# Transformer block: conditioned normalisation, causal attention, block-quantised gated feed-forward

A Trainium2 kernel in raw Bass, and a series of changes to it. Each change is traced through the code, then its result is given.

The kernel runs four phases one after the other: `setup_phase` quantises and transposes the feed-forward weights and computes the modulation `mod`, `qkv_phase` projects normalised groups of 512 tokens, `attention_phase` works on quads of four heads, and `ffn_phase` streams tiles of 128 tokens. Each phase is a block with one program per engine, and semaphore counts order the engines; `Chain` adds a wait after each DVE step whose result the next step reads. Queries and keys are split into three bf16 parts, written to DRAM and reloaded by `load_quad` as six stacked product terms in `q_in` and `k_in`, which rotate through three places. Three further rows carry the negated row maxima on the query side and ones on the key side. PSUM is one tensor of eight banks, `banks`, which the phases divide among their products.

## The inputs

The reference program's inputs, by name, type and shape:

~~~text
L0_attn_x: float32 [2, 2048, 256]
L0_attn_w_attn: float32 [256, 768]
L0_attn_b_attn: float32 [768]
L0_attn_w_proj: float32 [256, 256]
L0_attn_b_proj: float32 [256]
L0_ffn_w_gate: float32 [704, 256]
L0_ffn_w_up: float32 [704, 256]
L0_ffn_w_down: float32 [256, 704]
L0_c: float32 [2, 256]
L0_wmod: float32 [256, 1536]
~~~

## The kernel

This version passes the check below. Parts that the changes do not touch are left out, as marked.

~~~python
from contextlib import ExitStack
import concourse.bass as bass
from concourse import mybir
F32 = mybir.dt.float32
BF16 = mybir.dt.bfloat16
U32 = mybir.dt.uint32
ALU = mybir.AluOpType
ACT = mybir.ActivationFunctionType
AX = mybir.AxisListType
P = 128
B, T, C = 2, 2048, 256
H = 16
HD = C // H
I = 704
QB = 16
NT = T // P
GT = 512
NG = T // GT
CT = C // P
QUAD = 4
NQUAD = B * H // QUAD
QC = QUAD * HD
EPS = 1e-5
NEG = -3.0e38
IW = [P] * (I // P) + [I % P]
WR = 88
WA = I // WR
TERMS = [(0, 0), (0, 1), (1, 0), (1, 1), (0, 2), (2, 0)]
KR = HD * len(TERMS)
KRM = KR + 3
BUFS = 3
DOWN = 2.0 ** -22
TIES_DOWN = DOWN * (1.0 - 2.0 ** -21)
BELOW = 1.0 - 2.0 ** -16
def need(eng, sem, value):
    if isinstance(value, int) and value < 1:
        return
    eng.wait_ge(sem, value)
def wait_apart(eng, sem, value, passed):
    if isinstance(value, int):
        return need(eng, sem, value)
    eng.wait_ge(sem, value)
    eng.sem_inc(passed, 1)
class Chain:
    def __init__(self, eng, sem, base=0):
        self.eng, self.sem, self.base, self.n = eng, sem, base, 0
    def __call__(self, ins, passed=None):
        ins.then_inc(self.sem, 1)
        self.n += 1
        if passed is not None:
            wait_apart(self.eng, self.sem, self.base + self.n, passed)
        else:
            self.eng.wait_ge(self.sem, self.base + self.n)
def block_kernel(nc, x, w_attn, b_attn, w_proj, b_proj, w_gate, w_up, w_down, c, wmod, out):
    qs_dram = nc.dram_tensor("q_parts", [3, B * C, T], BF16, kind="Internal").ap()
    ks_dram = nc.dram_tensor("k_parts", [3, B * C, T], BF16, kind="Internal").ap()
    v_dram = nc.dram_tensor("v_quads", [NQUAD, T, QC], F32, kind="Internal").ap()
    y_dram = nc.dram_tensor("y_quads", [NQUAD, T, QC], F32, kind="Internal").ap()
    neg_dram = nc.dram_tensor("neg_rows_dram", [NG, 3, QUAD, GT // P, P], BF16, kind="Internal").ap()
    with ExitStack() as keep:
        def sb(name, shape, dt=F32):
            return keep.enter_context(nc.sbuf_tensor(name, shape, dt))
        kept = dict(
            identf=sb("identf", [P, P]), identb=sb("identb", [P, P], BF16),
            mask_q=sb("mask_q", [P, P], BF16),
            mod=sb("mod", [P, B, 6, C]),
            wproj=sb("wproj", [P, CT, C]), bproj=sb("bproj", [P, C]),
            wgT=sb("wgT", [P, CT, I]), wuT=sb("wuT", [P, CT, I]), wdT=sb("wdT", [P, len(IW), C]),
            nhalf=sb("nhalf", [P, 4]),
            wa=sb("wa", [P, CT, 3 * C]), bqk=sb("bqk", [P, 2 * CT]), bv_row=sb("bv_row", [1, C]),
            xg=sb("xg", [P, B, GT // P, C]),
            w_in=keep.enter_context(nc.semaphore("w_in")),
            x_in=[keep.enter_context(nc.semaphore(f"x_in{b}")) for b in range(B)],
            qk_in=[keep.enter_context(nc.semaphore(f"qk_in{j}")) for j in range(2)],
            banks=keep.enter_context(nc.psum_tensor("banks", [P, 8, 512], F32)),
        )
        setup_phase(nc, kept, x, w_attn, b_attn, w_proj, b_proj, w_gate, w_up, w_down, c, wmod)
        with ExitStack() as ring:
            kept["q_in"] = ring.enter_context(nc.sbuf_tensor("q_in", [KRM, BUFS * QUAD, T], BF16))
            kept["k_in"] = ring.enter_context(nc.sbuf_tensor("k_in", [KRM, BUFS * QUAD, T], BF16))
            qkv_phase(nc, kept, x, qs_dram, ks_dram, v_dram)
            attention_phase(nc, kept, qs_dram, ks_dram, v_dram, y_dram, neg_dram)
        ffn_phase(nc, kept, x, y_dram, out)
def quant_scale(dve, chain, src, tiles, nb):
    chain(dve.tensor_reduce(tiles["am"][:, 0:nb], src.rearrange("p (a b) -> p a b", b=QB), AX.X, ALU.max,
                            apply_absolute_value=True))
    chain(dve.tensor_scalar(tiles["am"][:, 0:nb], tiles["am"][:, 0:nb], 1.0 / 6.0, 1e-12, ALU.mult, ALU.max))
    chain(dve.tensor_scalar(tiles["back"][:, 0:nb], tiles["am"][:, 0:nb], -1.0 / DOWN, None, ALU.mult))
    return dve.reciprocal(tiles["inv"][:, 0:nb], tiles["am"][:, 0:nb])
def quant_normalise(pool, src, tiles, nb):
    return pool.tensor_tensor(tiles["xn"][:, 0:nb * QB].rearrange("p (a b) -> p a b", b=QB),
                              src.rearrange("p (a b) -> p a b", b=QB),
                              tiles["inv"][:, 0:nb].unsqueeze(2).to_broadcast([src.shape[0], nb, QB]), ALU.mult)
def quant_magic(act, tiles, n):
    act.activation(tiles["big"][:, 0:n], tiles["xn"][:, 0:n], ACT.Abs, scale=BELOW)
    return act.activation(tiles["xk"][:, 0:n], tiles["xn"][:, 0:n], ACT.Copy, scale=TIES_DOWN)
def quant_round(dve, chain, tiles, n):
    big, xk = tiles["big"][:, 0:n], tiles["xk"][:, 0:n]
    chain(dve.scalar_tensor_tensor(out=xk, in0=big, scalar=1.5, in1=xk, op0=ALU.max, op1=ALU.add))
    return dve.scalar_tensor_tensor(out=xk, in0=big, scalar=1.5, in1=xk, op0=ALU.max, op1=ALU.subtract)
def quant_back(pool, dst, tiles, nb):
    return pool.tensor_tensor(dst.rearrange("p (a b) -> p a b", b=QB),
                              tiles["xk"][:, 0:nb * QB].rearrange("p (a b) -> p a b", b=QB),
                              tiles["back"][:, 0:nb].unsqueeze(2).to_broadcast([dst.shape[0], nb, QB]), ALU.mult)
class Rows:
    def __init__(self, tiles, rows):
        self.tiles, self.rows = tiles, rows
    def __getitem__(self, name):
        return self.tiles[name][0:self.rows, :]
def load_x(eng, kept, x, i, b):
    eng.dma_start(kept["xg"][:, b, :, :], x[b, bass.ds(i * GT, GT), :].rearrange("(t p) c -> p t c", p=P))\
       .then_inc(kept["x_in"][b], 16)
def setup_phase(nc, kept, x, w_attn, b_attn, w_proj, b_proj, w_gate, w_up, w_down, c, wmod):
    banks, identf, mod = kept["banks"], kept["identf"], kept["mod"]
    with ExitStack() as ctx:
        def sb(name, shape, dt=F32):
            return ctx.enter_context(nc.sbuf_tensor(name, shape, dt))
        def sem(name):
            return ctx.enter_context(nc.semaphore(name))
# ... lines 120 to 156 left out
        def _(sp):
            sp.dma_start(wm[:], wmod.rearrange("(t p) n -> p t n", p=P)).then_inc(loaded_mod, 16)
            sp.dma_start(wg[:], w_gate.rearrange("(a p) c -> p a c", p=WR)).then_inc(loaded_w, 16)
            sp.dma_start(wu[:], w_up.rearrange("(a p) c -> p a c", p=WR)).then_inc(loaded_w, 16)
            sp.dma_start(wd[:], w_down.rearrange("(m p) i -> p m i", p=P)).then_inc(loaded_w, 16)
            sp.dma_start(kept["wproj"][:], w_proj.rearrange("(t p) n -> p t n", p=P)).then_inc(loaded_misc, 16)
            sp.dma_start(brow[:], b_proj.rearrange("(a n) -> a n", a=1)).then_inc(loaded_misc, 16)
            for b in range(B):
                load_x(sp, kept, x, 0, b)
            w_in = kept["w_in"]
            sp.dma_start(kept["wa"][:], w_attn.rearrange("(t p) n -> p t n", p=P)).then_inc(w_in, 16)
            sp.dma_start(kept["bv_row"][:], b_attn[2 * C:3 * C].rearrange("(a n) -> a n", a=1)).then_inc(w_in, 16)
            sp.dma_start(kept["bqk"][:], b_attn[0:2 * C].rearrange("(m p) -> p m", p=P),
                         allow_slow_non_contiguous=True).then_inc(w_in, 16)
            sp.wait_ge(loaded_misc, 32)
        @block.gpsimd
        def _(pool):
            for t, v in ((identf, 0.0), (kept["identb"], 0.0), (kept["mask_q"], 0.0)):
                pool.memset(t[:], v).then_inc(zeroed, 1)
            pool.memset(kept["nhalf"][:], -0.5).then_inc(consts, 1)
            pool.memset(ones[:], 1.0).then_inc(consts, 1)
            pool.wait_ge(zeroed, 3)
            for t in (identf, kept["identb"]):
                pool.affine_select(out=t[:], in_=t[:], compare_op=ALU.not_equal, fill=1.0, base=0,
                                   pattern=[[-1, P]], channel_multiplier=1).then_inc(idents, 1)
            pool.affine_select(out=kept["mask_q"][:], in_=kept["mask_q"][:], compare_op=ALU.is_ge, fill=NEG, base=0,
                               pattern=[[-1, P]], channel_multiplier=1).then_inc(idents, 1)
            n = len(pieces)
            for i in range(n + 2):
                if i < n:
                    rows, src = pieces[i]
                    pool.wait_ge(scaled, i + 1)
                    need(pool, magic, i - 2)
                    quant_normalise(pool, src, Rows(scratch[i % 3], rows), src.shape[1] // QB).then_inc(normed, 1)
                if i >= 2:
                    rows, src = pieces[i - 2]
                    pool.wait_ge(rounded, i - 1)
                    quant_back(pool, src, Rows(scratch[(i - 2) % 3], rows), src.shape[1] // QB)\
                        .then_inc(quantised, 1)
        @block.scalar
        def _(act):
            act.dma_start(cc[:, 0, :], c[:, 0:P].rearrange("b p -> p b"), allow_slow_non_contiguous=True)\
               .then_inc(loaded_mod, 16)
            act.dma_start(cc[:, 1, :], c[:, P:C].rearrange("b p -> p b"), allow_slow_non_contiguous=True)\
               .then_inc(loaded_mod, 16)
            act.wait_ge(loaded_mod, 48)
            act.activation(ec[:], cc[:], ACT.Exp, scale=-1.0).then_inc(c_exp, 1)
            for i, (rows, src) in enumerate(pieces):
                act.wait_ge(normed, i + 1)
                need(act, rounded, i - 2)
                need(act, quantised, i - 2)
                quant_magic(act, Rows(scratch[i % 3], rows), src.shape[1]).then_inc(magic, 1)
                if i < 2:
                    for k in range(3):
                        act.wait_ge(mod_mm, 3 * i + k + 1)
                        act.activation(mod[:, i, 2 * k:2 * k + 2, :].rearrange("p a c -> p (a c)"),
                                       banks[:, k, :], ACT.Copy).then_inc(mod_copied, 1)
            for i, (_, rows, _, width, dst) in enumerate(moves):
                act.wait_ge(wt_mm, i + 1)
                src = banks[0:rows, 4 + i % 4, 0:width]
                if dst.ndim == 3:
                    src = src.rearrange("p (k n) -> p k n", n=P)
                act.activation(dst, src, ACT.Copy).then_inc(wt_copied, 1)
        @block.vector
        def _(dve):
            chain = Chain(dve, dve_own)
            dve.wait_ge(c_exp, 1)
            chain(dve.tensor_scalar(ec[:], ec[:], 1.0, None, ALU.add))
            chain(dve.reciprocal(ec[:], ec[:]))
            dve.tensor_tensor(sc[:], cc[:], ec[:], ALU.mult).then_inc(c_silu, 1)
            dve.wait_ge(loaded_w, 48)
            n = len(pieces)
            for i in range(n + 1):
                if i < n:
                    rows, src = pieces[i]
                    need(dve, quantised, i - 2)
                    quant_scale(dve, chain, src, Rows(scratch[i % 3], rows), src.shape[1] // QB)\
                        .then_inc(scaled, 1)
                if i >= 1:
                    rows, src = pieces[i - 1]
                    dve.wait_ge(magic, i)
                    quant_round(dve, chain, Rows(scratch[(i - 1) % 3], rows), src.shape[1]).then_inc(rounded, 1)
                if i == 3:
                    dve.wait_ge(mod_copied, 6)
                    for k in (1, 4):
                        dve.tensor_scalar(mod[:, :, k, :], mod[:, :, k, :], 1.0, None, ALU.add)
                    for k in (2, 5):
                        chain(dve.tensor_scalar(flip[:], mod[:, :, k, :], 0.0, 2.0, ALU.is_ge, ALU.mult))
                        chain(dve.scalar_tensor_tensor(out=mod[:, :, k, :], in0=mod[:, :, k, :], scalar=-1.0,
                                                       in1=mod[:, :, k, :], op0=ALU.mult, op1=ALU.max))
                        chain(dve.tensor_scalar(mod[:, :, k, :], mod[:, :, k, :], 0.25, None, ALU.max))
                        chain(dve.scalar_tensor_tensor(out=mod[:, :, k, :], in0=flip[:], scalar=1.0, in1=mod[:, :, k, :],
                                                       op0=ALU.subtract, op1=ALU.mult))
            dve.wait_ge(bias_mm, 1)
            chain(dve.tensor_copy(kept["bproj"][:], banks[:, 3, 0:C]))
        @block.tensor
        def _(pe):
            pe.wait_ge(c_silu, 1)
            pe.wait_ge(loaded_mod, 48)
            for b in range(B):
                for k in range(3):
                    need(pe, mod_copied, 3 * b - 2 + k)
                    for t in range(CT):
                        mm = pe.matmul(banks[:, k, :], sc[:, t, b:b + 1].to_broadcast([P, P]),
                                       wm[:, t, k * 512:(k + 1) * 512], start=(t == 0), stop=(t == CT - 1))
                    mm.then_inc(mod_mm, 1)
            pe.wait_ge(loaded_misc, 32)
            pe.wait_ge(consts, 2)
            pe.matmul(banks[:, 3, 0:C], ones[:], brow[:], start=True, stop=True).then_inc(bias_mm, 1)
            pe.wait_ge(idents, 3)
            for i, (piece, rows, sources, _, _) in enumerate(moves):
                pe.wait_ge(quantised, piece + 1)
                need(pe, wt_copied, i - 3)
                for src, at, w in sources:
                    t = pe.transpose(banks[0:rows, 4 + i % 4, at:at + w], src, identf[0:w, 0:w])
                t.then_inc(wt_mm, 1)
def qkv_phase(nc, kept, x, qs_dram, ks_dram, v_dram):
    banks, identf, mod = kept["banks"], kept["identf"], kept["mod"]
    TG = GT // P
    M = 2 * CT
    ORDER = [("first", 0), ("first", 1), ("rest", 0), ("first", 2), ("rest", 1), ("first", 3), ("rest", 2), ("rest", 3)]
    with ExitStack() as ctx:
        def sb(name, shape, dt=F32):
            return ctx.enter_context(nc.sbuf_tensor(name, shape, dt))
        def sem(name):
            return ctx.enter_context(nc.semaphore(name))
        passed = sem("passed")
        wa, bqk, brow, xg, w_in, x_in = (kept[k] for k in ("wa", "bqk", "bv_row", "xg", "w_in", "x_in"))
        ones, bv = sb("ones1", [1, P]), sb("bv", [P, C])
        hn = sb("hn", [P, TG, C])
        stats, mv, rstd = sb("stats", [P, TG, 6]), sb("mv", [P, B, TG, 2]), sb("rstd", [P, B, TG])
        hT = sb("hT", [P, B, CT, GT])
        full = sb("full", [P, M, GT])
        rest = sb("rest", [P, M, GT])
        parts = sb("parts", [P, B, M, 3, GT], BF16)
        vs = sb("vs", [P, B, TG, C])
        consts, bias_mm, bias_ok = sem("consts1"), sem("bias_mm1"), sem("bias_ok")
        dve_own, pool_own = sem("dve_own1"), sem("pool_own1")
        moments, rstd_ok, h_ok, hT_mm, hT_ok = (sem(n) for n in ("moments", "rstd_ok", "h_ok", "hT_mm", "hT_ok"))
        qk_mm, first_ok, rest_ok, second_ok, third_ok = (sem(n) for n in
                                                         ("qk_mm", "first_ok", "rest_ok", "second_ok", "third_ok"))
        v_mm, v_ok = sem("v_mm"), sem("v_ok")
        parts_out = [sem(f"parts_out{b}") for b in range(B)]
        v_out = [sem(f"v_out{b}") for b in range(B)]
        block = ctx.enter_context(nc.Block())
        def units(eng, unit):
            for n in range(B):
                unit(n, 0, n)
            with eng.Fori(1, NG - 1) as i:
                for b in range(B):
                    unit(2 * i + b, i, b)
            for b in range(B):
                unit(2 * (NG - 1) + b, NG - 1, b)
        @block.sync
        def _(sp):
            def unit(n, i, b):
                if isinstance(n, int) and n == B * NG - 1:
                    sp.wait_ge(parts_out[0], 16 * M * NG)
                    load_quad(sp, kept, qs_dram, ks_dram, 0, 0, which=(0,))
                for m in range(M):
                    sp.wait_ge(third_ok, M * n + m + 1)
                    dram = qs_dram if m < CT else ks_dram
                    row = b * C + (m % CT) * P
                    sp.dma_start(dram[:, row:row + P, bass.ds(i * GT, GT)].rearrange("t p n -> p t n"),
                                 parts[:, b, m, :, :]).then_inc(parts_out[b], 16)
                sp.wait_ge(v_ok, 2 * n + 2)
                for t in range(TG):
                    sp.dma_start(v_dram[b * NG:(b + 1) * NG, bass.ds(i * GT + t * P, P), :].rearrange("g p d -> p g d"),
                                 vs[:, b, t, :].rearrange("p (g d) -> p g d", d=QC)).then_inc(v_out[b], 16)
            units(sp, unit)
            load_quad(sp, kept, qs_dram, ks_dram, 0, 0, which=(1,))
            for b in range(B):
                sp.wait_ge(parts_out[b], 16 * M * NG)
                sp.wait_ge(v_out[b], 16 * TG * NG)
        @block.gpsimd
        def _(pool):
            pool.memset(ones[:], 1.0).then_inc(consts, 1)
            def unit(n, i, b):
                wait_apart(pool, moments, n + 1, passed)
                pool.tensor_scalar(rstd[:, b, :], mv[:, b, :, 1], EPS, None, ALU.add).then_inc(pool_own, 1)
                pool.wait_ge(pool_own, n + 1)
                pool.tensor_tensor(rstd[:, b, :], rstd[:, b, :], kept["nhalf"][:], ALU.pow).then_inc(rstd_ok, 1)
            units(pool, unit)
        @block.vector
        def _(dve):
            dve.wait_ge(bias_mm, 1)
            dve.tensor_copy(bv[:], banks[:, 0, 0:C]).then_inc(bias_ok, 1)
            OWN = 3
            def take_moments(n, i, b):
                chain = Chain(dve, dve_own, OWN * n)
                dve.wait_ge(x_in[b], 16 * (i + 1))
                for t in range(TG):
                    ins = dve.bn_stats(stats[:, t, :], xg[:, b, t, :])
                chain(ins, passed=passed)
                for t in range(TG):
                    ins = dve.bn_aggr(mv[:, b, t, :], stats[:, t, :])
                ins.then_inc(moments, 1)
            def normalise(n, b):
                chain = Chain(dve, dve_own, OWN * n + 1)
                dve.wait_ge(rstd_ok, n + 1)
                need(dve, hT_mm, n)
                for t in range(TG):
                    ins = dve.tensor_scalar(hn[:, t, :], xg[:, b, t, :], mv[:, b, t, 0:1], rstd[:, b, t:t + 1],
                                            ALU.subtract, ALU.mult)
                chain(ins)
                bc = [mod[:, b, k, :].unsqueeze(1).to_broadcast([P, TG, C]) for k in (1, 0)]
                chain(dve.tensor_tensor(hn[:], hn[:], bc[0], ALU.mult))
                dve.tensor_tensor(hn[:], hn[:], bc[1], ALU.add).then_inc(h_ok, 1)
            def unit(n, i, b):
                if not isinstance(n, int) or n < B * NG - 1:
                    normalise(n + 1, 1 - b)
                if not isinstance(n, int) or n < B * NG - 2:
                    take_moments(n + 2, i + 1, b)
                for what, m in ORDER:
                    if what == "first":
                        dve.wait_ge(first_ok, M * n + m + 1)
                        if m == 0:
                            need(dve, third_ok, M * n)
                        dve.tensor_tensor(rest[:, m, :], full[:, m, :], parts[:, b, m, 0, :], ALU.subtract)\
                           .then_inc(rest_ok, 1)
                    else:
                        dve.wait_ge(second_ok, M * n + m + 1)
                        dve.tensor_tensor(parts[:, b, m, 2, :], rest[:, m, :], parts[:, b, m, 1, :],
                                          ALU.subtract).then_inc(third_ok, 1)
                need(dve, v_out[b], 16 * TG * i)
                for j in range(2):
                    dve.wait_ge(v_mm, 2 * n + j + 1)
                    dve.tensor_tensor(vs[:, b, 2 * j:2 * j + 2, :], banks[:, 6 + j, :].rearrange("p (t c) -> p t c", c=C),
                                      bv[:].unsqueeze(1).to_broadcast([P, 2, C]), ALU.add).then_inc(v_ok, 1)
            take_moments(0, 0, 0)
            normalise(0, 0)
            take_moments(1, 0, 1)
            units(dve, unit)
        @block.scalar
        def _(act):
            act.wait_ge(w_in, 48)
            act.mul(bqk[:, 0:CT], bqk[:, 0:CT], HD ** -0.5).then_inc(bias_ok, 1)
            act.wait_ge(bias_ok, 2)
            def turn_h(n, b):
                act.wait_ge(hT_mm, n + 1)
                need(act, v_mm, 2 * n - 2)
                act.activation(hT[:, b, :, :], banks[:, 0:2, :], ACT.Copy).then_inc(hT_ok, 1)
            def unit(n, i, b):
                if not isinstance(n, int) or n < B * NG - 2:
                    act.wait_ge(h_ok, n + 1)
                    load_x(act, kept, x, i + 1, b)
                for what, m in ORDER:
                    if what == "first":
                        act.wait_ge(qk_mm, M * n + m + 1)
                        if m == 0:
                            need(act, rest_ok, M * n)
                            need(act, parts_out[b], 16 * M * i)
                        s = HD ** -0.5 if m < CT else 1.0
                        act.activation(full[:, m, :], banks[:, 2 + m, :], ACT.Identity, bias=bqk[:, m:m + 1], scale=s)
                        act.activation(parts[:, b, m, 0, :], banks[:, 2 + m, :], ACT.Identity,
                                       bias=bqk[:, m:m + 1], scale=s).then_inc(first_ok, 1)
                    else:
                        act.wait_ge(rest_ok, M * n + m + 1)
                        act.activation(parts[:, b, m, 1, :], rest[:, m, :], ACT.Copy).then_inc(second_ok, 1)
                    if (what, m) == ("first", 2) and (not isinstance(n, int) or n < B * NG - 1):
                        turn_h(n + 1, 1 - b)
            turn_h(0, 0)
            units(act, unit)
        @block.tensor
        def _(pe):
            pe.wait_ge(w_in, 48)
            pe.wait_ge(consts, 1)
            pe.matmul(banks[:, 0, 0:C], ones[:], brow[:], start=True, stop=True).then_inc(bias_mm, 1)
            pe.wait_ge(bias_ok, 2)
            def turn_h(n):
                pe.wait_ge(h_ok, n + 1)
                need(pe, hT_ok, n)
                for t in range(TG):
                    for k in range(CT):
                        tr = pe.transpose(banks[:, k, t * P:(t + 1) * P], hn[:, t, k * P:(k + 1) * P], identf[:])
                tr.then_inc(hT_mm, 1)
            def unit(n, i, b):
                pe.wait_ge(hT_ok, n + 1)
                for m in range(M):
                    need(pe, first_ok, M * (n - 1) + m + 1)
                    if m == M - 1 and (not isinstance(n, int) or n < B * NG - 1):
                        turn_h(n + 1)
                    for k in range(CT):
                        mm = pe.matmul(banks[:, 2 + m, :], wa[:, k, m * P:(m + 1) * P], hT[:, b, k, :],
                                       start=(k == 0), stop=(k == CT - 1))
                    mm.then_inc(qk_mm, 1)
                need(pe, v_ok, 2 * n)
                for j in range(2):
                    for t in range(2):
                        for k in range(CT):
                            mm = pe.matmul(banks[:, 6 + j, t * C:(t + 1) * C],
                                           hT[:, b, k, (2 * j + t) * P:(2 * j + t + 1) * P], wa[:, k, 2 * C:3 * C],
                                           start=(k == 0), stop=(k == CT - 1))
                    mm.then_inc(v_mm, 1)
            turn_h(0)
            units(pe, unit)
def load_quad(sp, kept, qs_dram, ks_dram, G, place, which=(0, 1)):
    for j in which:
        lo, hi = [(0, GT), (GT, T)][j]
        for r, (tq, tk) in enumerate(TERMS):
            for dst, dram, term in ((kept["q_in"], qs_dram, tq), (kept["k_in"], ks_dram, tk)):
                sp.dma_start(dst[r * HD:(r + 1) * HD, bass.ds(place * QUAD, QUAD), lo:hi],
                             dram[term, bass.ds(G * QC, QC), lo:hi].rearrange("(h d) n -> d h n", d=HD))\
                  .then_inc(kept["qk_in"][j], 16)
STEPS = [(qb, kt) for qb in range(NG) for kt in range((qb + 1) * GT // P)]
UNITS = []
# ... lines 463 to 468 left out
NS, NU, NP = len(STEPS), len(UNITS), 2 * len(STEPS)
MAX_FROM, MAX_TO = 1, 39
SLOTS = 4
# ... lines 472 to 499 left out
OWN_MAX = 4
EVENTS = NU + 2 * NG
def events_before(G):
    if isinstance(G, int) and G < 1:
        return 0 if G < 0 else NU + NG
    return EVENTS * G + NU + NG - 1
# ... lines 506 to 509 left out
def attention_phase(nc, kept, qs_dram, ks_dram, v_dram, y_dram, neg_dram):
    banks, identf, identb = kept["banks"], kept["identf"], kept["identb"]
    with ExitStack() as ctx:
        def sb(name, shape, dt=F32):
            return ctx.enter_context(nc.sbuf_tensor(name, shape, dt))
        def sem(name):
            return ctx.enter_context(nc.semaphore(name))
# ... lines 517 to 529 left out
        RING = {False: [4, 5, 7], True: [4, 5, 7, 0, 1, 2, 3]}
# ... lines 531 to 559 left out
        def sync_part(sp, G, kind, ahead):
            if kind in ("first", "middle"):
                load_v(sp, G + 1)
            if ahead:
                need(sp, sT_mm, NP * G)
                for j in range(2):
                    sp.wait_ge(qk_in[j], 192 * (G + 2))
                load_quad(sp, kept, qs_dram, ks_dram, G + 2, (G + 2) % BUFS)
            for _, _, (what, qb), n, _ in ring(G, kind):
                event_no = events_before(G) + n + 1
                if what == "max":
                    sp.wait_ge(ring_read, event_no)
                    sp.dma_start(neg_dram[qb].rearrange("k h t q -> (k h t) q"), neg_rows[:]).then_inc(neg_out, 16)
                    sp.wait_ge(neg_out, 16 * (NG * (G + 1) + qb + 1))
                    sp.dma_start(q_in[KR:KRM, bass.ds((G + 1) % BUFS * QUAD, QUAD), qb * GT:(qb + 1) * GT],
                                 neg_dram[qb].rearrange("k h t q -> k h (t q)")).then_inc(rows_in[qb], 16)
                elif what == "y" and qb < 0:
                    sync_y(sp, G - 1, NG - 1, event_no)
                elif what == "y":
                    sync_y(sp, G, qb, event_no)
# ... lines 580 to 600 left out
        def tensor_part(pe, G, buf, kind):
            def max_unit(u, bank):
                uqb, t, (h0, nh), j, keys, diagonal = UNITS[u]
                if u == 0:
                    pe.wait_ge(qk_in[0], 192 * (G + 2))
                if uqb == 1 and UNITS[u - 1][0] == 0:
                    pe.wait_ge(qk_in[1], 192 * (G + 2))
                q0, first = uqb * GT + t * P, (buf + 1) % BUFS * QUAD + h0
                for i in range(nh):
# ... lines 610 to 644 left out
        def finish_y(dve, chain, G, qb, event_no, bank):
# ... lines 646 to 650 left out
            dve.tensor_tensor(ys[:, qb % 2, :, :, :], o[:, :, :, 0:HD],
                              rsum[:].unsqueeze(3).to_broadcast([P, 4, QUAD, HD]), ALU.mult).then_inc(ring_read, 1)
        def vector_part(dve, G, buf, kind):
            chain = Chain(dve, dve_own, links(G))
            for _, _, (what, i), n, bank in ring(G, kind):
                if what == "unit":
# ... lines 657 to 661 left out
                    if i + 1 == NU or UNITS[i + 1][0] != qb:
# ... lines 663 to 668 left out
                        chain(dve.tensor_copy(neg3[:, 1, :], rem[:]))
                        dve.tensor_tensor(neg3[:, 2, :], rem[:], neg3[:, 1, :], ALU.subtract).then_inc(neg_ok, 1)
                elif what == "max":
                    dve.wait_ge(neg_turned, NG * (G + 1) + i + 1)
# ... lines 673 to 685 left out
        def scalar_part(act, G, kind):
            for s, (qb, kt) in enumerate(STEPS):
# ... lines 688 to 694 left out
                if s and kt == 0:
                    take_o(act, G, qb - 1)
        def quads(eng, body):
            body(0, 0, "first")
            with eng.Fori(0, (NQUAD - 2) // BUFS) as i:
                for k in range(1, BUFS + 1):
                    body(BUFS * i + k, k % BUFS, "middle")
            body(NQUAD - 1, (NQUAD - 1) % BUFS, "last")
        LAST = NQUAD - 1
        @block.sync
        def _(sp):
            load_v(sp, 0)
            sync_part(sp, -1, "maxima", True)
            sync_part(sp, 0, "first", True)
            with sp.Fori(1, NQUAD - 2) as G:
                sync_part(sp, G, "middle", True)
            sync_part(sp, NQUAD - 2, "middle", False)
            sync_part(sp, LAST, "last", False)
            sync_y(sp, LAST, NG - 1, events_before(LAST) + NG + 1)
            for y in y_out:
                sp.wait_ge(y, 16 * NQUAD * NG // 2)
        @block.gpsimd
        def _(pool):
            for i in range(BUFS):
                pool.memset(v_in[i][:, :, :, HD:2 * HD], 1.0).then_inc(consts, 1)
            pool.wait_ge(consts, BUFS)
            pool.memset(k_in[KR:KRM, :, :], 1.0).then_inc(consts, 1)
            pool.wait_ge(consts, BUFS + 1)
            def spread(G, buf):
                need(pool, pv_mm, NS * (G - 1))
                wait_apart(pool, v_here, 16 * (G + 1), passed)
                pool.tensor_copy(v_in[buf][:, :, :, 0:HD], v_stage[:]).then_inc(v_ok, 1)
            def part(G, buf, kind):
                for s, (qb, kt) in enumerate(STEPS):
                    if kt >= 4 * qb:
                        lo = kt * P - qb * GT
                        diagonal = probs[:, s % 2, :, lo:lo + P]
                        wait_apart(pool, exp_ok, NP * G + 2 * s + 2, passed)
                        pool.affine_select(out=diagonal, in_=diagonal, compare_op=ALU.is_ge, fill=0.0, base=0,
                                           pattern=[[0, QUAD], [1, P]], channel_multiplier=-1).then_inc(masked, 1)
                    if s == 4 and kind != "last":
                        spread(G + 1, (buf + 1) % BUFS)
            spread(0, 0)
            quads(pool, part)
        @block.scalar
        def _(act):
            quads(act, lambda G, buf, kind: scalar_part(act, G, kind))
            take_o(act, LAST, NG - 1)
        @block.vector
        def _(dve):
            vector_part(dve, -1, BUFS - 1, "maxima")
            quads(dve, lambda G, buf, kind: vector_part(dve, G, buf, kind))
            finish_y(dve, Chain(dve, dve_own, links(LAST) + NG), LAST, NG - 1, events_before(LAST) + NG,
                     RING[False][NG % 3])
        @block.tensor
        def _(pe):
            tensor_part(pe, -1, BUFS - 1, "maxima")
            pe.wait_ge(consts, BUFS + 1)
            pe.wait_ge(ring_read, events_before(0))
            quads(pe, lambda G, buf, kind: tensor_part(pe, G, buf, kind))
            values(pe, NQUAD, NQUAD % BUFS, -1)
            pe.wait_ge(ring_read, events_before(LAST) + NG)
            turn_y(pe, NG * LAST + NG - 1, RING[False][NG % 3])
def ffn_phase(nc, kept, x, y_dram, out):
    banks, identf, mod = kept["banks"], kept["identf"], kept["mod"]
    NTILE = B * NT
    STAGES = 8
    FIRST = 10
    NB1, NB2 = C // QB, I // QB
    HI = I // 2
    with ExitStack() as ctx:
        def sb(name, shape, dt=F32):
            return ctx.enter_context(nc.sbuf_tensor(name, shape, dt))
        def sem(name):
            return ctx.enter_context(nc.semaphore(name))
# ... lines 770 to 793 left out
        block = ctx.enter_context(nc.Block())
        def run(eng, step):
            for s in range(FIRST):
                step(s, s % 2)
# ... lines 798 to 808 left out
        def _(sp):
            def load(n, b, j):
                sp.dma_start(xt[:, b, :], x[b, bass.ds(j * P, P), :]).then_inc(xy_in[b], 16)
                sp.dma_start(yt[:, b, :].rearrange("p (g d) -> p g d", d=QC),
                             y_dram[b * NG:(b + 1) * NG, bass.ds(j * P, P), :].rearrange("g p d -> p g d"))\
                  .then_inc(xy_in[b], 16)
            def step(s, par, j):
                if not isinstance(s, int) or s < NTILE:
                    need(sp, x2_ok, s - 1)
                    load(s, par, j)
                if (t := tile(s, par, 7)):
                    n, b = t
                    sp.wait_ge(out_ok, n + 1)
                    jo = j - 4 if par == 0 else j - 3
                    sp.dma_start(out[b, bass.ds(jo * P, P), :], ot[:, b, :]).then_inc(out_done[b], 16)
            for s in range(FIRST):
                step(s, s % 2, s // 2)
            with sp.Fori(FIRST // 2, NTILE // 2) as j:
                for b in range(2):
                    step(2 * j + b, b, j)
            for s in range(NTILE, NTILE + STAGES - 1):
                step(s, s % 2, s // 2)
            for b in range(2):
                sp.wait_ge(out_done[b], 16 * NT)
        @block.gpsimd
        def _(pool):
            def step(s, par):
                if (t := tile(s, par, 2)):
                    n, b = t
                    pool.wait_ge(q1["scaled"], n + 1)
                    need(pool, q1["magic"], n - 1)
                    quant_normalise(pool, hn[:, b, :], tiles1[b], NB1).then_inc(q1["normed"], 1)
                if (t := tile(s, par, 1)):
                    n, b = t
                    need(pool, hn_ok, n - 1)
                    wait_apart(pool, moments, n + 1, passed)
                    pool.tensor_scalar(rstd[:, b:b + 1], mv[:, b, 1:2], EPS, None, ALU.add).then_inc(pool_own, 1)
                    pool.wait_ge(pool_own, 2 * n + 1)
                    pool.tensor_tensor(rstd[:, b:b + 1], rstd[:, b:b + 1], kept["nhalf"][:, 0:1], ALU.pow)\
                        .then_inc(rstd_ok, 1)
                if (t := tile(s, par, 4)):
                    n, b = t
                    pool.wait_ge(q2["scaled"], n + 1)
                    need(pool, q2["magic"], n - 1)
                    quant_normalise(pool, act_in[:, b, :], tiles2[b], NB2).then_inc(q2["normed"], 1)
                if (t := tile(s, par, 1)):
                    n, b = t
                    pool.wait_ge(hn_ok, n + 1)
                    pool.tensor_tensor(hn[:, b, :], hn[:, b, :], mod[:, b, 4, :], ALU.mult).then_inc(pool_own, 1)
                    pool.wait_ge(pool_own, 2 * n + 2)
                    pool.tensor_tensor(hn[:, b, :], hn[:, b, :], mod[:, b, 3, :], ALU.add).then_inc(mod_ok, 1)
                if (t := tile(s, par, 2)):
                    n, b = t
                    pool.wait_ge(q1["rounded"], n + 1)
                    quant_back(pool, hn[:, b, :], tiles1[b], NB1).then_inc(q1["quantised"], 1)
                if (t := tile(s, par, 5)):
                    n, b = t
                    pool.wait_ge(q2["rounded"], n + 1)
                    quant_back(pool, act_in[:, b, :], tiles2[b], NB2).then_inc(q2["quantised"], 1)
            run(pool, step)
        @block.vector
        def _(dve):
            OWN = {7: 1, 5: 1, 4: 3, 2: 4, 1: 3}
# ... lines 872 to 875 left out
            def step(s, par):
                chain = Chain(dve, dve_own, before(s))
                if (t := tile(s, par, 2)):
                    n, b = t
                    dve.wait_ge(mod_ok, n + 1)
                    need(dve, q1["quantised"], n - 1)
                    quant_scale(dve, chain, hn[:, b, :], tiles1[b], NB1).then_inc(q1["scaled"], 1)
                if (t := tile(s, par, 7)):
                    n, b = t
# ... lines 885 to 887 left out
                    dve.tensor_tensor(ot[:, b, :], ot[:, b, :], x2[:, bass.ds(n, 1), :].rearrange("p a c -> p (a c)"),
                                      ALU.add).then_inc(out_ok, 1)
                if (t := tile(s, par, 1)):
                    n, b = t
# ... lines 892 to 930 left out
        def _(act):
            def step(s, par):
                if (t := tile(s, par, 6)):
                    n, b = t
                    act.wait_ge(h2T_mm, n + 1)
                    need(act, down_mm, n)
                    act.activation(h2T[:, 0:4, :], banks[:, 6, :].rearrange("p (k n) -> p k n", n=P), ACT.Copy)
                    act.activation(h2T[:, 4, :], banks[:, 7, 0:P], ACT.Copy)
                    act.activation(h2T[0:IW[-1], 5, :], banks[0:IW[-1], 7, P:2 * P], ACT.Copy).then_inc(h2T_ok, 1)
                if (t := tile(s, par, 2)):
                    n, b = t
                    act.wait_ge(q1["normed"], n + 1)
                    need(act, q1["quantised"], n - 1)
                    quant_magic(act, tiles1[b], C).then_inc(q1["magic"], 1)
                if (t := tile(s, par, 3)):
                    n, b = t
                    act.wait_ge(gate_mm, n + 1)
                    need(act, h_ok, n - 1)
                    act.activation(gate[:, b, :].rearrange("p (a n) -> p a n", a=2), banks[:, 2:4, 0:HI], ACT.Silu)\
                       .then_inc(silu_ok, 1)
                if (t := tile(s, par, 0)):
                    n, b = t
                    act.wait_ge(yT_mm, n + 1)
                    need(act, proj_mm, n)
                    act.activation(yT[:], banks[:, 0, 0:C].rearrange("p (k n) -> p k n", n=P), ACT.Copy)\
                       .then_inc(yT_ok, 1)
                if (t := tile(s, par, 4)):
                    n, b = t
                    act.wait_ge(q2["normed"], n + 1)
                    need(act, q2["quantised"], n - 1)
                    quant_magic(act, tiles2[b], I).then_inc(q2["magic"], 1)
                if (t := tile(s, par, 2)):
                    n, b = t
                    act.wait_ge(hqT_mm, n + 1)
                    need(act, up_mm, n - 1)
                    act.activation(hqT[:, b, :, :], banks[:, 0, C:2 * C].rearrange("p (k n) -> p k n", n=P), ACT.Copy)\
                       .then_inc(hqT_ok, 1)
            run(act, step)
# ... lines 969 to 1021 left out
_INS = ['L0_attn_x', 'L0_attn_w_attn', 'L0_attn_b_attn', 'L0_attn_w_proj', 'L0_attn_b_proj', 'L0_ffn_w_gate',
        'L0_ffn_w_up', 'L0_ffn_w_down', 'L0_c', 'L0_wmod']
_OUTS = [((B, T, C), 'float32')]
def kernel(**inputs):
# ... lines 1026 to 1031 left out
    for name in _INS:
        a = _np.ascontiguousarray(inputs[name])
        arrays[f"in_{name}"] = a
        args.append(nc.dram_tensor(f"in_{name}", a.shape, _mybir.dt.from_np(a.dtype), kind="ExternalInput").ap())
    for i, (shape, dtype) in enumerate(_OUTS):
        dt = _mybir.dt.from_np(_np.dtype(dtype))
        args.append(nc.dram_tensor(f"out_{i}", shape, dt, kind="ExternalOutput").ap())
# ... lines 1039 to 1042 left out
~~~

## The check

Each version is built for the chip and then run in the instruction-level simulator with its race detector on. The run must end, and the outputs must be finite and agree with the reference within bounds. A version can fail by a data race (a PSUM bank conflict among them), a semaphore race, a deadlock, NaN or inf, wrong values, a read of memory that it has not written, or a refusal by the build. The simulator fills memory that was never written with NaN and refuses most reads of bytes that still belong to an earlier tile.

## Change 1, to the kernel above

~~~diff
--- before.py
+++ after.py
@@ -236,17 +236,16 @@
                     rows, src = pieces[i - 1]
                     dve.wait_ge(magic, i)
                     quant_round(dve, chain, Rows(scratch[(i - 1) % 3], rows), src.shape[1]).then_inc(rounded, 1)
-                if i == 3:
-                    dve.wait_ge(mod_copied, 6)
-                    for k in (1, 4):
-                        dve.tensor_scalar(mod[:, :, k, :], mod[:, :, k, :], 1.0, None, ALU.add)
-                    for k in (2, 5):
-                        chain(dve.tensor_scalar(flip[:], mod[:, :, k, :], 0.0, 2.0, ALU.is_ge, ALU.mult))
-                        chain(dve.scalar_tensor_tensor(out=mod[:, :, k, :], in0=mod[:, :, k, :], scalar=-1.0,
-                                                       in1=mod[:, :, k, :], op0=ALU.mult, op1=ALU.max))
-                        chain(dve.tensor_scalar(mod[:, :, k, :], mod[:, :, k, :], 0.25, None, ALU.max))
-                        chain(dve.scalar_tensor_tensor(out=mod[:, :, k, :], in0=flip[:], scalar=1.0, in1=mod[:, :, k, :],
-                                                       op0=ALU.subtract, op1=ALU.mult))
+            dve.wait_ge(mod_copied, 6)
+            for k in (1, 4):
+                dve.tensor_scalar(mod[:, :, k, :], mod[:, :, k, :], 1.0, None, ALU.add)
+            for k in (2, 5):
+                chain(dve.tensor_scalar(flip[:], mod[:, :, k, :], 0.0, 2.0, ALU.is_ge, ALU.mult))
+                chain(dve.scalar_tensor_tensor(out=mod[:, :, k, :], in0=mod[:, :, k, :], scalar=-1.0,
+                                               in1=mod[:, :, k, :], op0=ALU.mult, op1=ALU.max))
+                chain(dve.tensor_scalar(mod[:, :, k, :], mod[:, :, k, :], 0.25, None, ALU.max))
+                chain(dve.scalar_tensor_tensor(out=mod[:, :, k, :], in0=flip[:], scalar=1.0, in1=mod[:, :, k, :],
+                                               op0=ALU.subtract, op1=ALU.mult))
             dve.wait_ge(bias_mm, 1)
             chain(dve.tensor_copy(kept["bproj"][:], banks[:, 3, 0:C]))
         @block.tensor
~~~

The change moves the DVE adjustments of `mod` (slots 1, 4, 2 and 5) out of iteration `i == 3` of the piece loop and places them after that loop, ahead of the `bias_mm` wait. Two things are to be checked: whether `mod_copied` reaches 6 without needing anything DVE does after the loop, and whether every reader of the adjusted `mod` runs after the setup block ends.

ACT raises `mod_copied` three times in each of its first two piece iterations, so 6 needs `normed` at 2 and `mod_mm` at 6. `normed` at 2 needs `scaled` at 2, which DVE gives in loop iterations 0 and 1. PE's `mod_mm` needs `c_silu`, signalled by DVE ahead of the loop, and `loaded_mod` at 48, three loads of 16. Its `need(pe, mod_copied, 3 * b - 2 + k)` asks for nothing when `b` is 0 and for 1, 2 and 3 when `b` is 1, which ACT's iteration 0 supplies. Nothing here stands behind DVE's loop.

The eight adjustments of slots 2 and 5 each go through `chain`, which counts its own calls, so the move only renumbers the waits on `dve_own`. The additions to slots 1 and 4 precede those eight waited operations on the same engine. The printed readers are DVE's `normalise` in `qkv_phase`, on slots 1 and 0, and Pool in `ffn_phase`, on slots 4 and 3. DVE's setup program ends only after `chain(dve.tensor_copy(kept["bproj"][:], banks[:, 3, 0:C]))`, so both phases find `mod` adjusted.

Verdict: it passes the check.

Result: the version passed the check.

## Change 2, on top of change 1

~~~diff
--- before.py
+++ after.py
@@ -67,18 +67,14 @@
             wproj=sb("wproj", [P, CT, C]), bproj=sb("bproj", [P, C]),
             wgT=sb("wgT", [P, CT, I]), wuT=sb("wuT", [P, CT, I]), wdT=sb("wdT", [P, len(IW), C]),
             nhalf=sb("nhalf", [P, 4]),
-            wa=sb("wa", [P, CT, 3 * C]), bqk=sb("bqk", [P, 2 * CT]), bv_row=sb("bv_row", [1, C]),
-            xg=sb("xg", [P, B, GT // P, C]),
-            w_in=keep.enter_context(nc.semaphore("w_in")),
-            x_in=[keep.enter_context(nc.semaphore(f"x_in{b}")) for b in range(B)],
             qk_in=[keep.enter_context(nc.semaphore(f"qk_in{j}")) for j in range(2)],
             banks=keep.enter_context(nc.psum_tensor("banks", [P, 8, 512], F32)),
         )
-        setup_phase(nc, kept, x, w_attn, b_attn, w_proj, b_proj, w_gate, w_up, w_down, c, wmod)
+        setup_phase(nc, kept, w_proj, b_proj, w_gate, w_up, w_down, c, wmod)
         with ExitStack() as ring:
             kept["q_in"] = ring.enter_context(nc.sbuf_tensor("q_in", [KRM, BUFS * QUAD, T], BF16))
             kept["k_in"] = ring.enter_context(nc.sbuf_tensor("k_in", [KRM, BUFS * QUAD, T], BF16))
-            qkv_phase(nc, kept, x, qs_dram, ks_dram, v_dram)
+            qkv_phase(nc, kept, x, w_attn, b_attn, qs_dram, ks_dram, v_dram)
             attention_phase(nc, kept, qs_dram, ks_dram, v_dram, y_dram, neg_dram)
         ffn_phase(nc, kept, x, y_dram, out)
 def quant_scale(dve, chain, src, tiles, nb):
@@ -107,10 +103,7 @@
         self.tiles, self.rows = tiles, rows
     def __getitem__(self, name):
         return self.tiles[name][0:self.rows, :]
-def load_x(eng, kept, x, i, b):
-    eng.dma_start(kept["xg"][:, b, :, :], x[b, bass.ds(i * GT, GT), :].rearrange("(t p) c -> p t c", p=P))\
-       .then_inc(kept["x_in"][b], 16)
-def setup_phase(nc, kept, x, w_attn, b_attn, w_proj, b_proj, w_gate, w_up, w_down, c, wmod):
+def setup_phase(nc, kept, w_proj, b_proj, w_gate, w_up, w_down, c, wmod):
     banks, identf, mod = kept["banks"], kept["identf"], kept["mod"]
     with ExitStack() as ctx:
         def sb(name, shape, dt=F32):
@@ -161,13 +154,6 @@
             sp.dma_start(wd[:], w_down.rearrange("(m p) i -> p m i", p=P)).then_inc(loaded_w, 16)
             sp.dma_start(kept["wproj"][:], w_proj.rearrange("(t p) n -> p t n", p=P)).then_inc(loaded_misc, 16)
             sp.dma_start(brow[:], b_proj.rearrange("(a n) -> a n", a=1)).then_inc(loaded_misc, 16)
-            for b in range(B):
-                load_x(sp, kept, x, 0, b)
-            w_in = kept["w_in"]
-            sp.dma_start(kept["wa"][:], w_attn.rearrange("(t p) n -> p t n", p=P)).then_inc(w_in, 16)
-            sp.dma_start(kept["bv_row"][:], b_attn[2 * C:3 * C].rearrange("(a n) -> a n", a=1)).then_inc(w_in, 16)
-            sp.dma_start(kept["bqk"][:], b_attn[0:2 * C].rearrange("(m p) -> p m", p=P),
-                         allow_slow_non_contiguous=True).then_inc(w_in, 16)
             sp.wait_ge(loaded_misc, 32)
         @block.gpsimd
         def _(pool):
@@ -269,7 +255,7 @@
                 for src, at, w in sources:
                     t = pe.transpose(banks[0:rows, 4 + i % 4, at:at + w], src, identf[0:w, 0:w])
                 t.then_inc(wt_mm, 1)
-def qkv_phase(nc, kept, x, qs_dram, ks_dram, v_dram):
+def qkv_phase(nc, kept, x, w_attn, b_attn, qs_dram, ks_dram, v_dram):
     banks, identf, mod = kept["banks"], kept["identf"], kept["mod"]
     TG = GT // P
     M = 2 * CT
@@ -280,8 +266,9 @@
         def sem(name):
             return ctx.enter_context(nc.semaphore(name))
         passed = sem("passed")
-        wa, bqk, brow, xg, w_in, x_in = (kept[k] for k in ("wa", "bqk", "bv_row", "xg", "w_in", "x_in"))
-        ones, bv = sb("ones1", [1, P]), sb("bv", [P, C])
+        wa = sb("wa", [P, CT, 3 * C])
+        bqk, brow, ones, bv = sb("bqk", [P, M]), sb("bvrow", [1, C]), sb("ones1", [1, P]), sb("bv", [P, C])
+        xg = sb("xg", [P, B, TG, C])
         hn = sb("hn", [P, TG, C])
         stats, mv, rstd = sb("stats", [P, TG, 6]), sb("mv", [P, B, TG, 2]), sb("rstd", [P, B, TG])
         hT = sb("hT", [P, B, CT, GT])
@@ -289,7 +276,8 @@
         rest = sb("rest", [P, M, GT])
         parts = sb("parts", [P, B, M, 3, GT], BF16)
         vs = sb("vs", [P, B, TG, C])
-        consts, bias_mm, bias_ok = sem("consts1"), sem("bias_mm1"), sem("bias_ok")
+        w_in, consts, bias_mm, bias_ok = sem("w_in"), sem("consts1"), sem("bias_mm1"), sem("bias_ok")
+        x_in = [sem(f"x_in{b}") for b in range(B)]
         dve_own, pool_own = sem("dve_own1"), sem("pool_own1")
         moments, rstd_ok, h_ok, hT_mm, hT_ok = (sem(n) for n in ("moments", "rstd_ok", "h_ok", "hT_mm", "hT_ok"))
         qk_mm, first_ok, rest_ok, second_ok, third_ok = (sem(n) for n in
@@ -298,6 +286,9 @@
         parts_out = [sem(f"parts_out{b}") for b in range(B)]
         v_out = [sem(f"v_out{b}") for b in range(B)]
         block = ctx.enter_context(nc.Block())
+        def load(eng, i, b):
+            src = x[b, bass.ds(i * GT, GT), :].rearrange("(t p) c -> p t c", p=P)
+            eng.dma_start(xg[:, b, :, :], src).then_inc(x_in[b], 16)
         def units(eng, unit):
             for n in range(B):
                 unit(n, 0, n)
@@ -308,6 +299,12 @@
                 unit(2 * (NG - 1) + b, NG - 1, b)
         @block.sync
         def _(sp):
+            for b in range(B):
+                load(sp, 0, b)
+            sp.dma_start(wa[:], w_attn.rearrange("(t p) n -> p t n", p=P)).then_inc(w_in, 16)
+            sp.dma_start(brow[:], b_attn[2 * C:3 * C].rearrange("(a n) -> a n", a=1)).then_inc(w_in, 16)
+            sp.dma_start(bqk[:], b_attn[0:2 * C].rearrange("(m p) -> p m", p=P),
+                         allow_slow_non_contiguous=True).then_inc(w_in, 16)
             def unit(n, i, b):
                 if isinstance(n, int) and n == B * NG - 1:
                     sp.wait_ge(parts_out[0], 16 * M * NG)
@@ -398,7 +395,7 @@
             def unit(n, i, b):
                 if not isinstance(n, int) or n < B * NG - 2:
                     act.wait_ge(h_ok, n + 1)
-                    load_x(act, kept, x, i + 1, b)
+                    load(act, i + 1, b)
                 for what, m in ORDER:
                     if what == "first":
                         act.wait_ge(qk_mm, M * n + m + 1)
~~~

The change moves the `wa`, `bqk`, bias-row and `xg` buffers, their semaphores and first loads from `kept` and `setup_phase` into `qkv_phase`. Two things are to be checked: whether every first read of these buffers follows a full wait on `w_in` or `x_in[b]`, and whether all setup accesses to the SBUF bytes they now occupy finish before the new loads write them.

Three loads raise `w_in` by 16 each, for `wa`, `brow` and `bqk`. ACT's scaling of `bqk` and PE's bias matmul on `brow`, which precedes its use of `wa`, both stand behind a wait on `w_in` at 48, the full count. Each `x_in[b]` receives 16 from the first load, and `take_moments` waits for `16 * (i + 1)` before `bn_stats` reads `xg`. The next load into the same half waits for `h_ok` at `n + 1`, raised after `normalise` has chained past its reads of `xg`. One load per half is in flight at a time.

In setup, `loaded_mod` at 48, `loaded_w` at 48 and `loaded_misc` at 32 are each awaited, so no load is left over. The engine work on the setup tensors is awaited too: `mod_mm` and `wt_mm` by ACT, `bias_mm` and `magic` by DVE, `quantised` by PE, and DVE's chained steps by DVE. `setup_phase` ends its block on every engine before `qkv_phase` enters its own, so the new loads write bytes with no access outstanding.

Verdict: it passes the check.

Result: the version passed the check.

## Change 3, on top of change 2

~~~diff
--- before.py
+++ after.py
@@ -306,9 +306,9 @@
             sp.dma_start(bqk[:], b_attn[0:2 * C].rearrange("(m p) -> p m", p=P),
                          allow_slow_non_contiguous=True).then_inc(w_in, 16)
             def unit(n, i, b):
-                if isinstance(n, int) and n == B * NG - 1:
-                    sp.wait_ge(parts_out[0], 16 * M * NG)
-                    load_quad(sp, kept, qs_dram, ks_dram, 0, 0, which=(0,))
+                if not isinstance(n, int) or n < B * NG - 2:
+                    sp.wait_ge(h_ok, n + 1)
+                    load(sp, i + 1, b)
                 for m in range(M):
                     sp.wait_ge(third_ok, M * n + m + 1)
                     dram = qs_dram if m < CT else ks_dram
@@ -320,7 +320,11 @@
                     sp.dma_start(v_dram[b * NG:(b + 1) * NG, bass.ds(i * GT + t * P, P), :].rearrange("g p d -> p g d"),
                                  vs[:, b, t, :].rearrange("p (g d) -> p g d", d=QC)).then_inc(v_out[b], 16)
             units(sp, unit)
-            load_quad(sp, kept, qs_dram, ks_dram, 0, 0, which=(1,))
+            sp.wait_ge(parts_out[0], 16 * M * NG)
+            for G in range(2):
+                load_quad(sp, kept, qs_dram, ks_dram, G, G)
+            for j in range(2):
+                sp.wait_ge(kept["qk_in"][j], 192 * 2)
             for b in range(B):
                 sp.wait_ge(parts_out[b], 16 * M * NG)
                 sp.wait_ge(v_out[b], 16 * TG * NG)
~~~

The change adds per-unit `xg` loads on the sync queue and has `qkv_phase` load quads 0 and 1 whole after its units, waiting for both. Two things are to be checked: whether each `x_in[b]` count in `take_moments` means that group's `xg` data has landed with no other write pending, and whether `attention_phase`'s `qk_in` thresholds match all `load_quad` transfers issued.

In unit 0 of `qkv_phase`, SP now waits for `h_ok` at 1 and runs `load(sp, i + 1, b)`. ACT's unit still holds `load(act, i + 1, b)` behind the same wait. Both write `xg[:, 0, :, :]` from rows 512 to 1023 of `x[0]`, and each adds 16 to `x_in[0]`. Of the loads into this half, `h_ok` at 1 only implies that the first was awaited, at 16; neither new write waits for the other's 16, and they sit on different queues. The Trainium skill's page "DMA: Bandwidth & Descriptors" gives a kernel author no ordering of two DMAs' writes but a waited completion semaphore, so the two writes race.

The counts break as well. `take_moments` waits for 32, which eight completions from each load can reach with half the engines' data missing; group 2's threshold of 48 is met by the loads of groups 0 and 1 alone.

For `qk_in`, one `load_quad` half is 12 transfers, 192. Quads 0 and 1 bring 384, yet `sync_part(sp, -1, "maxima", True)` issues quad 1 again, so 384 no longer covers that rewrite. This second fault lies in the later phase; the `xg` writes collide first.

Verdict: it fails with a data race.

Result: the version failed with a data race.

~~~text
RaceCondition: Single-core race (core 0)
WRITE(xg) without proper synchronization with prior op WRITE(xg) that updates x_in0 to 32, but this WRITE only waited on x_in0 >= 16. Both are SDMA packets (numbered per (queue, engine) ring, over the whole run, in the order their producers registered them): prior is packets on HWDGE queue of SP (qSPDynamicHW) engines 0,1,2,3,4,5,6,7,8,9,10,11,12,13,14,15 (#11 on engine 0); current is packets on HWDGE queue of Activation (qActDynamicHW) engines 0,1,2,3,4,5,6,7,8,9,10,11,12,13,14,15 (#2 on engine 0): different DMA queues, and nothing but a waited semaphore orders packets across queues. Remedy:  [cut]
[cut]
~~~

## Change 4, on top of change 2

~~~diff
--- before.py
+++ after.py
@@ -168,16 +168,16 @@
             pool.affine_select(out=kept["mask_q"][:], in_=kept["mask_q"][:], compare_op=ALU.is_ge, fill=NEG, base=0,
                                pattern=[[-1, P]], channel_multiplier=1).then_inc(idents, 1)
             n = len(pieces)
-            for i in range(n + 2):
+            for i in range(n + 1):
                 if i < n:
                     rows, src = pieces[i]
                     pool.wait_ge(scaled, i + 1)
-                    need(pool, magic, i - 2)
-                    quant_normalise(pool, src, Rows(scratch[i % 3], rows), src.shape[1] // QB).then_inc(normed, 1)
-                if i >= 2:
-                    rows, src = pieces[i - 2]
-                    pool.wait_ge(rounded, i - 1)
-                    quant_back(pool, src, Rows(scratch[(i - 2) % 3], rows), src.shape[1] // QB)\
+                    need(pool, magic, i - 1)
+                    quant_normalise(pool, src, Rows(scratch[i % 2], rows), src.shape[1] // QB).then_inc(normed, 1)
+                if i >= 1:
+                    rows, src = pieces[i - 1]
+                    pool.wait_ge(rounded, i)
+                    quant_back(pool, src, Rows(scratch[(i - 1) % 2], rows), src.shape[1] // QB)\
                         .then_inc(quantised, 1)
         @block.scalar
         def _(act):
@@ -189,9 +189,9 @@
             act.activation(ec[:], cc[:], ACT.Exp, scale=-1.0).then_inc(c_exp, 1)
             for i, (rows, src) in enumerate(pieces):
                 act.wait_ge(normed, i + 1)
-                need(act, rounded, i - 2)
-                need(act, quantised, i - 2)
-                quant_magic(act, Rows(scratch[i % 3], rows), src.shape[1]).then_inc(magic, 1)
+                need(act, rounded, i - 1)
+                need(act, quantised, i - 1)
+                quant_magic(act, Rows(scratch[i % 2], rows), src.shape[1]).then_inc(magic, 1)
                 if i < 2:
                     for k in range(3):
                         act.wait_ge(mod_mm, 3 * i + k + 1)
@@ -215,8 +215,8 @@
             for i in range(n + 1):
                 if i < n:
                     rows, src = pieces[i]
-                    need(dve, quantised, i - 2)
-                    quant_scale(dve, chain, src, Rows(scratch[i % 3], rows), src.shape[1] // QB)\
+                    need(dve, quantised, i - 1)
+                    quant_scale(dve, chain, src, Rows(scratch[i % 2], rows), src.shape[1] // QB)\
                         .then_inc(scaled, 1)
                 if i >= 1:
                     rows, src = pieces[i - 1]
~~~

The change makes the setup quantisation loops rotate through two `scratch` sets instead of three, with waits and `quant_back` one piece behind instead of two. Two things are to be checked: whether the `i - 1` waits on `quantised`, `magic` and `rounded` cover piece `i - 2`'s last uses of `scratch[i % 2]`, and whether the three engines' loops always advance under these waits.

`quantised` at `i - 1` means that `quant_back` has finished pieces 0 to `i - 2`, the last use of `back` and `xk` in `scratch[i % 2]`. `magic` at `i - 1` frees `xn` of piece `i - 2`, and `rounded` at `i - 1` frees its `big`. The waits cover that reuse among the lines that rotate through two sets.

For progress, DVE's scale of piece `i` needs Pool's `quant_back` of piece `i - 2`, in Pool's iteration `i - 1`. That needs `scaled` at `i` and `rounded` at `i - 1`, both from DVE's iteration `i - 1`. That rounding needs ACT's iteration `i - 2`, whose waits on DVE's and Pool's loops reach no later than their iteration `i - 2`, so no circle forms.

DVE's rounding line is outside the diff: `quant_round(dve, chain, Rows(scratch[(i - 1) % 3], rows), src.shape[1])`. Pieces 0 and 1 agree with the new rotation. At `i == 3` DVE waits for `magic` at 3, and ACT has put piece 2 in set 0, since 2 % 2 is 0. DVE opens set 2, since 2 % 3 is 2. Scale, normalise and magic now fill only sets 0 and 1, so set 2's `big` is read unwritten.

Verdict: it reads memory that it has not written, or goes out of bounds.

Result: the version read memory that it had not written, or went out of bounds.

~~~text
RuntimeError: Attempt to read data for sbuf tensor big2 (id: 42) accessed memory that's uninitialized
~~~

## Change 5, on top of change 2

~~~diff
--- before.py
+++ after.py
@@ -700,7 +700,7 @@
         @block.sync
         def _(sp):
             load_v(sp, 0)
-            sync_part(sp, -1, "maxima", True)
+            sync_part(sp, -1, "maxima", False)
             sync_part(sp, 0, "first", True)
             with sp.Fori(1, NQUAD - 2) as G:
                 sync_part(sp, G, "middle", True)
@@ -713,9 +713,6 @@
         def _(pool):
             for i in range(BUFS):
                 pool.memset(v_in[i][:, :, :, HD:2 * HD], 1.0).then_inc(consts, 1)
-            pool.wait_ge(consts, BUFS)
-            pool.memset(k_in[KR:KRM, :, :], 1.0).then_inc(consts, 1)
-            pool.wait_ge(consts, BUFS + 1)
             def spread(G, buf):
                 need(pool, pv_mm, NS * (G - 1))
                 wait_apart(pool, v_here, 16 * (G + 1), passed)
@@ -744,8 +741,8 @@
                      RING[False][NG % 3])
         @block.tensor
         def _(pe):
+            pe.wait_ge(consts, BUFS)
             tensor_part(pe, -1, BUFS - 1, "maxima")
-            pe.wait_ge(consts, BUFS + 1)
             pe.wait_ge(ring_read, events_before(0))
             quads(pe, lambda G, buf, kind: tensor_part(pe, G, buf, kind))
             values(pe, NQUAD, NQUAD % BUFS, -1)
~~~

The change passes `ahead=False` to the "maxima" `sync_part`, drops the Pool memset of `k_in[KR:KRM]`, and has PE wait for `consts` at `BUFS` before the maxima. Two things are to be checked: whether `k_in[KR:KRM]` is written before any matmul reads it, and whether quad 1 is loaded so that `qk_in` reaches the `192 * 2` awaited in `sync_part(sp, 0, "first", True)`.

`HD` is 16 and `TERMS` has six entries, so `KR` is 96 and `KRM` is 99. `load_quad` writes rows `r * HD` to `(r + 1) * HD` for `r` from 0 to 5, which is rows 0 to 95 of `q_in` and `k_in`. The "max" step of `sync_part` fills `q_in[KR:KRM, ...]` from `neg_dram`. The removed memset was the printed writer of `k_in[KR:KRM]`, the ones that multiply those maxima when a score matmul contracts over all 99 rows. PE's moved wait on `consts` at `BUFS` covers only the three `v_in` memsets. Quad 0's scores therefore meet three unwritten `k_in` rows; on a chip those rows would hold stale bytes instead of ones.

The second place fails too. `qkv_phase` loads quad 0 only, leaving each `qk_in[j]` at 192, and with `ahead` false quad 1 is never issued. SP then parks in `sync_part(sp, 0, "first", True)` on 384. The read is met first: SP's maxima pass has already issued the copies of quad 0's maxima rows, quad 0's step 0 scores read nothing of quad 1, whose maxima on PE start after that step, as `MAX_FROM` being 1 indicates, and a parked wait is a deadlock only once no engine can move.

Verdict: it reads memory that it has not written, or goes out of bounds.

Result: the version read memory that it had not written, or went out of bounds.

~~~text
RuntimeError: Attempt to read data for sbuf tensor k_in (id: 45) accessed memory that's partially uninitialized
~~~
